# A change to a kernel

A Trainium2 kernel in raw Bass. Each change is traced through the code before it is run; then its result is given, and at the end why.

## The inputs

From the reference program:

~~~python
kernel_name = 'mk_gnn_preln_d1_gnn_r16_673c24'
~~~

The reference program's inputs, by name, type and shape:

~~~text
x: float32 [1024, 512]
src: int32 [16384]
dst: int32 [16384]
L0_gnn_cond: float32 [16, 256, 512]
L0_gnn_bn_w: float32 [512]
L0_gnn_bn_b: float32 [512]
L0_gnn_gcn_in_w: float32 [512, 512]
L0_gnn_gcn_in_b: float32 [512]
L0_gnn_gcn_out_w: float32 [512, 512]
L0_gnn_gcn_out_b: float32 [512]
L0_gnn_Wq: float32 [4, 512, 512]
L0_gnn_Wk: float32 [4, 512, 512]
L0_gnn_Wv: float32 [4, 512, 512]
L0_gnn_Wo: float32 [4, 512, 512]
L0_gnn_ln2_w: float32 [4, 512]
L0_gnn_ln2_b: float32 [4, 512]
L0_gnn_ln3_w: float32 [4, 512]
L0_gnn_ln3_b: float32 [4, 512]
L0_gnn_geglu_w: float32 [4, 512, 4096]
L0_gnn_geglu_b: float32 [4, 4096]
L0_gnn_ffo_w: float32 [4, 2048, 512]
L0_gnn_ffo_b: float32 [4, 512]
~~~

## The kernel

This version passes the check below. Parts that the changes do not touch are left out, as marked.

~~~python
import concourse.bass as bass
from concourse import mybir
from contextlib import ExitStack
def gnn_preln_kernel(
    nc: bass.Bass,
    x: bass.AP,
    src: bass.AP,
    dst: bass.AP,
    condT: bass.AP,
    pieces: bass.AP,
    cols: bass.AP,
    rows: bass.AP,
    out: bass.AP,
):
# ... lines 15 to 22 left out
    P = 128
    N, D = x.shape
    NT, KC = N // P, D // P
# ... lines 26 to 28 left out
    E = src.shape[0] * src.shape[1]
    CHUNKS = E // P
# ... lines 31 to 43 left out
    FIRST_ORDER = (0, 1, 2, 3, 8, 9, 4, 5, 6, 7)
    COL = {"bn_w": 0, "bn_b": 4, "ln2_w": 8, "ln2_b": 24, "ln3_w": 40, "ln3_b": 56, "geglu_b": 72}
    EPS = 1e-5
    FLUSHES = 3
    FLUSH = (CHUNKS + NT - 1) // FLUSHES
    SLOTS = CHUNKS + NT
    RING = 8
    HEAVY, PICKS = 1024.0, 32
    G_FIRST, G_STEP = 15, 14
# ... lines 53 to 61 stand in the diff
    with ExitStack() as ctx:
        def sb(name, shape, dt, where=ctx):
            return where.enter_context(nc.sbuf_tensor(name, shape, dt))
        def sem(name):
            return ctx.enter_context(nc.semaphore(name))
        stage = sb("stage", [P, 2, 1024], f32)
        o_full = sb("o_full", [P, PAIRS, P], f32)
        full = sb("full", [P, 2, D], f32)
        bias_row = sb("bias_row", [P, D], f32)
        cols_sb = sb("cols_sb", [P, cols.shape[1]], f32)
# ... lines 72 to 77 stand in the diff
        rstd = sb("rstd", [P, 1], f32)
        nmx = sb("nmx", [P, 2], f32)
        rsum = sb("rsum", [P, 2], f32)
        rinv = sb("rinv", [P, 2], f32)
        deg = sb("deg", [P, NT], f32)
        dinv = sb("dinv", [P, NT], f32)
        bn = sb("bn", [P, 8], f32)
        x_stats = sb("x_stats", [P, NT, 6], f32)
        x_mv = sb("x_mv", [P, NT, 2], f32)
        x_veps = sb("x_veps", [P, NT], f32)
        x_rstd = sb("x_rstd", [P, NT], f32)
        index = sb("index", [P, 1], f32)
        need = sb("need", [P, 1], f32)
        rows_sum = sb("rows_sum", [P, NT], f32)
        heavy = sb("heavy", [P, NT], f16)
        seat = sb("seat", [P, NT], f32)
        seats = sb("seats", [P, PICKS], f32)
        steps = sb("steps", [P, 32], f32)
        stairs = sb("stairs", [P, 33], f32)
        x_nm = sb("x_nm", [P, NT], f32)
        first_c = sb("first_c", [P, 1], f32)
        start_c = sb("start_c", [P, NT], f32)
        def overlay(*uses):
            made = []
            for use in uses:
                with ExitStack() as where:
                    made.append([sb(*one, where) for one in use])
            big = max(sum(size(one) for one in use) for use in uses)
            ctx.enter_context(nc.sbuf_tensor(f"room_of_{uses[0][0][0]}", [P, big], mybir.dt.int8))
            return made
# ... lines 108 to 112 left out
        (oT_hi, oT_lo), (z2_b, z2_c), (sums_s,) = overlay(
# ... lines 114 to 116 left out
        (h,), (oh_s, oh_d, iota0, iota1, shift, minus, before, ones16, ind, ge, per_col, need_row), (_, raw0) = overlay(
            [("h", [P, NT, D], f32)],
            [("oh_s", [P, RING, P], f16), ("oh_d", [P, RING, HALF], f16), ("iota0", [P, SLOTS + 1], f16),
# ... lines 120 to 122 left out
            [("over_h", [P, 2, 1024], f32), ("raw0", [P, 2, 1024], f32)])
        (w_hi,), (_, dig_h, xs_a) = overlay(
            [("w_hi", [P, 4, KC, D], f32r)],
            [("over_wq_hi", [P, KC, D], f32), ("dig_h", [P, NT, HALF], f32), ("xs_a", [P, NT // 2, D], f32)])
# ... lines 127 to 134 stand in the diff
        (at_lo,), (counts,), (z1, x1), (v_hi, v_lo), (wg_hi, wg_lo), (hs_lo, pick1, lo_c1, xs_c1) = overlay(
            [("at_lo", [P, NT, N], f32r)],
            [("counts", [P, NT, N], f32)],
            [("z1", [P, NT, D], f32), ("x1", [P, NT, D], f32)],
# ... lines 139 to 142 left out
        (x0T,), (oh_s2, oh_d2), (at16,), (kT_hi, kT_lo, pT, xT2_hi), (wf_hi, wf_lo) = overlay(
            [("x0T", [P, KC, N], f32)],
            [("oh_s2", [P, RING, P], f16), ("oh_d2", [P, RING, HALF], f16)],
# ... lines 146 to 149 left out
        (d_low, d_high), (xs_hi,), (pe_, pn, z2, xT2_lo), (f0_hi, f0_lo) = overlay(
            [("d_low", [P, CHUNKS, 32], f16), ("d_high", [P, 32, CHUNKS], f16)],
# ... lines 152 to 155 left out
        (xs_lo,), (z3,), (f1_hi, f1_lo) = overlay(
# ... lines 157 to 159 left out
        (ends_i, low_i, pay, d5, chunk, lane, srt, bank_i), (pick0, lo_c0, xs_c0, later, ones_u), (
            qbd_hi, qbd_lo), (gel, ff) = overlay(
            [("ends_i", [P, 2, CHUNKS], i32), ("low_i", [P, CHUNKS], i32), ("pay", [P, 2, CHUNKS], f32),
             ("d5", [P, 2, CHUNKS], f16), ("chunk", [P, CHUNKS], f32),
             ("lane", [P, CHUNKS], f32), ("srt", [P, 4, SLOTS], f32), ("bank_i", [P, SLOTS], i32)],
# ... lines 165 to 177 left out
        d5_i = dig_l[:, 1, 0:2 * CHUNKS].bitcast(i32).rearrange("p (a n) -> p a n", a=2)
        blk_i = dig_l[:, 2, 0:CHUNKS].bitcast(i32)
        def halves(ap):
            return ap.rearrange("p (n two) -> p n two", two=2)
        def y_place(k):
            return x1[:, 2 * k:2 * k + 2, :].rearrange("p a n -> p (a n)")
        pay_word, lane_of = pay[:, 0, :], pay[:, 1, :]
# ... lines 185 to 192 stand in the diff
        def stairs_by_scalar(c):
            return sum(not stair_by_vector(n) for n in range(c + 1))
        def ring_of(j):
            return (oh_s, oh_d) if j % (2 * RING) < RING else (oh_s2, oh_d2)
# ... lines 197 to 216 left out
        pos, chunk_up = ps[:, 7, 0:CHUNKS], ps[:, 7, CHUNKS:2 * CHUNKS]
# ... lines 218 to 230 left out
        ends_ok, ind_ok, d5_ok, pay_ok = sem("ends_ok"), sem("ind_ok"), sem("d5_ok"), sem("pay_ok")
        col_mm, col_ok, upto_ok, n_mm, need_ok = (sem("col_mm"), sem("col_ok"), sem("upto_ok"), sem("n_mm"),
                                                  sem("need_ok"))
        strip_ok, a_acc = sem("strip_ok"), sem("a_acc")
# ... lines 235 to 241 stand in the diff
        rs, first_rs = sem("rs"), sem("first_rs")
        x_ln, x_rs, x1_ok, x_end_ok = sem("x_ln"), sem("x_rs"), sem("x1_ok"), sem("x_end_ok")
        x0_ok, x0_far, res_ok, x0_mm, x0T_ok = sem("x0_ok"), sem("x0_far"), sem("res_ok"), sem("x0_mm"), sem("x0T_ok")
        bn_ok, bnf_ok, y_far, y_hi, y_lo = sem("bn_ok"), sem("y_far"), sem("bnf_ok"), sem("y_hi"), sem("y_lo")
        c_hi, c_lo, c_near = sem("c_hi"), sem("c_lo"), sem("c_near")
        oh_ok, sign_ok, oh_used, a_hi, a_lo = sem("oh_ok"), sem("sign_ok"), sem("oh_used"), sem("a_hi"), sem("a_lo")
        a_digit, a_low, a_dec = sem("a_digit"), sem("a_low"), sem("a_dec")
        agg_half = sem("agg_half")
        deg_mm, deg_ok, dinv_ok = sem("deg_mm"), sem("deg_ok"), sem("dinv_ok")
        g_mm, xs_ok, xs_hi_ok, xs_lo_ok, agg_mm, gcn_ok = (
            sem("g_mm"), sem("xs_ok"), sem("xs_hi_ok"), sem("xs_lo_ok"), sem("agg_mm"), sem("gcn_ok"))
        w_hi_ok, w_ok = sem("w_hi_ok"), sem("w_ok")
# ... lines 254 to 282 left out
        def attn_place(part, which, half):
            return (w_hi, w_lo)[part][:, which, 2 * half:2 * half + 2, :].rearrange("p k n -> p (k n)")
# ... lines 285 to 332 left out
        def _(sp):
# ... lines 334 to 340 left out
            def piece(n, slot, first=False):
                if not first:
                    sp.wait_ge(w_ok, n - 1)
                sp.dma_start(stage[:, slot, :], pieces[FIRST_ORDER[n]]).then_inc(stage_in[slot], 16)
# ... lines 345 to 347 left out
                piece(n, n % 2)
            for n in range(4, 6):
                piece(n, n % 2)
            sp.wait_ge(oh_used, CHUNKS + FLUSH * FLUSHES)
            sp.dma_start(raw0[:, :, :].rearrange("p a n -> p (a n)"), condT[0].rearrange("p k n -> p (k n)"))\
              .then_inc(raw_in, 16)
            piece(6, 0)
            for n in range(7, FIRST_PIECES):
                piece(n, n % 2)
            sp.wait_ge(picked, 3)
            sp.dma_start(pick_s, bits(pick0[:, :, :].rearrange("p t n -> p (t n)"))).then_inc(low_out, 16)
            sp.dma_start(low_s, bits(lo_c0[0:PICKS, :])).then_inc(low_out, 16)
            sp.wait_ge(w_ok, FIRST_PIECES)
# ... lines 361 to 366 left out
            def counts_back(n):
                s = TAIL_ORDER[2 * n]
                sp.dma_start(bits(at_hi[:, s:s + 2, :].rearrange("p t n -> p (t n)")), at_s[:, s * N:(s + 2) * N])\
                    .then_inc(at_in[n], 16)
            def layer(l, last=False):
                wait_apart(sp, w_ok, FIRST_PIECES + PIECES * l)
# ... lines 373 to 377 left out
                def load_piece(r, at):
                    sp.wait_ge(w_ok, FIRST_PIECES + PIECES * l + r - 1)
# ... lines 380 to 384 left out
                def load_set(q, c):
                    r = set_piece(q, c)
                    place = stage[:, r % 2, :].rearrange("p (b k n) -> p b k n", b=4, k=2)
                    sp.wait_ge(w_ok, FIRST_PIECES + PIECES * l + r - 1)
                    for v in range(2):
                        part = pieces[bass.ds(FIRST_PIECES + PIECES * l + 4 * q - 1, 2)]                            .rearrange("r p (k v n) -> p r k v n", k=2, v=2)[:, :, :, v, c * P:(c + 1) * P]
                        for row in range(2):
                            sp.dma_start(place[:, (1 + row, 3 * row)[v]], part[:, row]).then_inc(set_in[c], 16)
# ... lines 393 to 403 left out
                sp.wait_ge(w_ok, FIRST_PIECES + PIECES * l + DOWN_PIECE[MG - 1] + 1)
# ... lines 405 to 422 left out
            sp.wait_ge(w_ok, FIRST_PIECES + PIECES * L)
            for half, buf in enumerate((xs_a, xs_b)):
# ... lines 425 to 435 left out
        def _(pool):
# ... lines 437 to 444 left out
            pool.iota(iota0[:, :], pattern=[[1, SLOTS + 1]], base=0, channel_multiplier=0,
# ... lines 446 to 451 left out
                      allow_small_or_imprecise_dtypes=True).then_inc(steps_ok, 1)
            pool.memset(shift[:, :], SHIFT).then_inc(const_ok, 1)
            pool.memset(minus[:, :], MINUS).then_inc(const_ok, 1)
# ... lines 455 to 460 stand in the diff
            def w_low(n, slot, hi, lo):
                pool.wait_ge(w_hi_ok, n + 1)
                pool.tensor_tensor(lo, stage[:, slot, :], bits(hi), ALU.subtract).then_inc(w_ok, 1)
            pool.wait_ge(d5_ok, 1)
            pool.wait_ge(iota_ok, 1)
            pool.tensor_tensor(d_low[:, :, :], d5[:, 0, :].unsqueeze(2).broadcast_to([P, CHUNKS, 32]),
                               iota0[:, 0:32].unsqueeze(1).broadcast_to([P, CHUNKS, 32]),
                               ALU.subtract).then_inc(d_low_ok, 1)
            for half in range(2):
                part = slice(half * NT // 2, (half + 1) * NT // 2)
                pool.wait_ge(x_ln, NT * half + NT)
                pool.tensor_scalar(x_veps[:, part], x_mv[:, part, 1], EPS, None, ALU.add).then_inc(x_rs, 1)
# ... lines 473 to 475 left out
                pool.tensor_tensor(x_nm[:, part], x_mv[:, part, 0], x_rstd[:, part], ALU.mult).then_inc(x_rs, 1)
                pool.wait_ge(x_rs, 4 * half + 3)
                pool.tensor_scalar(x_nm[:, part], x_nm[:, part], -1.0, None, ALU.mult).then_inc(x_rs, 1)
                if half == 0:
                    w_low(0, 0, attn_place(0, 0, 0), attn_place(1, 0, 0))
            pool.wait_ge(b_ln, 2 * KC)
            pool.tensor_scalar(x_veps[:, 0:KC], x_mv[:, 0:KC, 1], EPS, None, ALU.add).then_inc(b_rs, 1)
# ... lines 483 to 486 left out
            def zero_q():
                pool.memset(bits(qbd_hi[:, :, :, :]), 0.0).then_inc(qb_zero, 1)
                pool.memset(bits(qbd_lo[:, :, :, :]), 0.0).then_inc(qb_zero, 1)
# ... lines 490 to 495 stand in the diff
                               bits(cond_hi[0][:, 2:4, :].rearrange("p k n -> p (k n)")), ALU.subtract)\
                .then_inc(c_lo, 1)
            first_rsqrt(0)
# ... lines 499 to 501 left out
            for l in range(L):
# ... lines 503 to 535 left out
                def down_low(q):
                    r = DOWN_PIECE[q]
                    w_low(FIRST_PIECES + PIECES * l + r, r % 2, down_place(0, q), down_place(1, q))
                def ahead_low(m):
                    r = AHEAD_PIECE[m]
                    w_low(FIRST_PIECES + PIECES * l + r, r % 2, attn_place(0, m // 2, m % 2), attn_place(1, m // 2, m % 2))
                def set_low(q, c):
# ... lines 543 to 551 left out
                    if full_set:
                        pool.tensor_tensor(lo[:, A21, :], stage[:, r % 2, 0:256], bits(hi[:, A21, :]),
                                           ALU.subtract).then_inc(w_ok, 1)
                    else:
                        pool.tensor_tensor(lo[:, 3:7, :], sums_s[:, :, :], bits(hi[:, 3:7, :]),
                                           ALU.subtract).then_inc(w_ok, 1)
# ... lines 558 to 594 left out
        def _(act):
            def w_high(n, slot, place):
                wait_apart(act, stage_in[slot], 8 * n + (16 if slot == 0 else 8))
                act.activation(place, stage[:, slot, :], ACT.Copy).then_inc(w_hi_ok, 1)
# ... lines 599 to 606 left out
            for b in range(NT):
                last = act.activation(upto[:, b, :], before[:, :], ACT.Identity, scale=deg[:, b:b + 1])
            last.then_inc(upto_ok, 1)
            act.wait_ge(n_mm, 1)
            act.activation(need[0:NT, :], ps[0:NT, 1, 0:1], ACT.Copy, scale=1.0 / P, bias=(P - 1) / 2 / P)\
                .then_inc(need_ok, 1)
            act.wait_ge(need_ok, 1)
            act.activation(need[0:NT, :], need[0:NT, :], ACT.Copy, bias=ROUND).then_inc(need_ok, 1)
            act.wait_ge(need_ok, 2)
            act.activation(need_row[0:NT, :], need[0:NT, 0:1].broadcast_to([NT, P]), ACT.Copy, bias=-ROUND)\
                .then_inc(need_ok, 1)
            def d_apart(first, end):
                for v in range(first, end):
                    last = act.activation(d_high[:, v, :], d5[:, 1, :], ACT.Sign, scale=2.0, bias=steps[:, v:v + 1])
# ... lines 621 to 624 left out
            def z1_of(t):
                act.wait_ge(x_rs, 4)
                act.activation(z1[:, t, :], x1[:, t, :], ACT.Identity, scale=x_rstd[:, t:t + 1],
                               bias=x_nm[:, t:t + 1]).then_inc(x0_ok, 1)
            def x0T_of(t):
                act.wait_ge(x0_mm, t + 1)
                act.activation(x0T[:, :, t * P:(t + 1) * P],
                               ps[:, 4 + t % 4, :].rearrange("p (k n) -> p k n", n=P), ACT.Relu)\
                    .then_inc(x0T_ok, 1)
            def y_high(k):
                act.wait_ge(bn_ok, 3)
                act.activation(yT_hi[:, k, :], x0T[:, k, :], ACT.Identity, scale=bn[:, k:k + 1],
                               bias=bn[:, KC + k:KC + k + 1]).then_inc(y_hi, 1)
            def y_by_scalar(k):
                act.activation(y_place(k), x0T[:, k, :], ACT.Identity, scale=bn[:, k:k + 1],
                               bias=bn[:, KC + k:KC + k + 1]).then_inc(y_far, 1)
# ... lines 641 to 643 left out
            def xs_of_g(t):
                act.wait_ge(g_mm, t + 1)
                act.activation(xs_of(t), ps[:, 4 + t % 4, :], ACT.Identity, scale=dinv[:, t:t + 1])\
                    .then_inc(xs_ok, 1)
                xs_high(t)
            def sign(c):
                if c >= RING:
                    act.wait_ge(oh_used, c - RING + 1)
                act.activation(oh_d[:, c % RING, 0:SLOTS + 1], iota0[:, :], ACT.Sign, scale=-1.0,
                               bias=chunk[:, c:c + 1])\
                    .then_inc(sign_ok, 1)
            def signs(first, end):
                for c in range(first, end):
                    if not stair_by_vector(c):
                        sign(c)
            for n in range(2):
                w_high(n, n, attn_place(0, 0, n))
# ... lines 661 to 675 left out
            for t in range(NT):
                first = G_FIRST + 1 + G_STEP * t
                signs(first, min(first + G_STEP, CHUNKS))
# ... lines 679 to 681 left out
            def a_digits(f):
                def cut_at(t):
                    if f == 2:
                        act.wait_ge(a_acc, t + 1)
                    act.activation(high_of(f, t), ps[:, t, :], ACT.Copy, scale=1 / DIGIT).then_inc(a_digit, 1)
                def high(t):
                    act.wait_ge(a_dec, t + 1)
                    act.activation(at_hi[:, t, :], at16[:, t, :], ACT.Copy, bias=FLUSHES * MID_LOW,
                                   accum_out=rows_sum[:, t:t + 1]).then_inc(a_hi, 1)
                act.wait_ge(oh_used, CHUNKS + FLUSH * (f + 1))
# ... lines 692 to 695 left out
                if f == 2:
                    for t in range(2, NT):
                        high(t)
                    for half in range(2):
                        r = slice(half * NT // 2, (half + 1) * NT // 2)
# ... lines 701 to 731 stand in the diff
            act.wait_ge(agg_half, 1)
            act.wait_ge(raw_in, 16)
            act.wait_ge(at_out, 32)
            for part in range(2):
                cond_high(0, 0, part, raw0)
            act.wait_ge(agg_mm, NT)
            for l in range(L):
# ... lines 739 to 753 left out
                def q_copy(use, p):
                    bank = (X_BANK, Y_BANK)[p % 2] if use else FIRST_BANK[p]
                    act.wait_ge(q_mm, 2 * FIRST * l + FIRST * use + p + 1)
                    act.activation(z3[:, FIRST:2 * FIRST, p * P:(p + 1) * P],
                                   ps[:, bank, :].rearrange("d (t n) -> d t n", n=P), ACT.Copy, scale=Q_SCALE)\
# ... lines 759 to 777 left out
                def x3_high(t):
                    wait_apart(act, t3_mm, NT * l + t + 1)
                    for k in range(KC):
                        last = act.activation(z3[:, t, k * P:(k + 1) * P],
                                              ps[:, T3_BANK[t], k * P:(k + 1) * P], ACT.Identity,
                                              scale=cols_sb[:, bass.ds(COL["ln3_w"] + KC * l + k, 1)],
                                              bias=cols_sb[:, bass.ds(COL["ln3_b"] + KC * l + k, 1)])
# ... lines 785 to 789 left out
                def piece_high(r, place):
                    wait_apart(act, stage_in[r % 2], 16 * (FIRST_PIECES // 2 + LOADS * l + loads(r)))
                    act.activation(place, stage[:, r % 2, :], ACT.Copy).then_inc(w_hi_ok, 1)
                def up_high(r):
                    piece_high(r, up_place(0, 0, r))
                def unit(u, g, p, par, t, last=False, first=False, opens_last=False):
# ... lines 796 to 799 left out
                    for b in range(2):
                        e = act.activation(pe_[:, b, :], ps[:, S_BANK, b * M:(b + 1) * M], ACT.Exp,
                                           bias=nmx[:, b:b + 1], accum_out=rsum[:, b:b + 1])
# ... lines 803 to 874 left out
                def gelu(s):
                    wait_apart(act, u_mm, 6 * l + s + 1)
                    act.activation(gel[:, s % 2, :], ps[:, step_bank(0, 0, s, 1), :], ACT.Gelu,
                                   bias=gate_bias(0, s % 2)).then_inc(gel_ok, 1)
# ... lines 879 to 921 left out
                def set_gelu(q, c, e):
                    n = short_set(l, q, c)
                    wait_apart(act, sum_ok, 5 * n + (3, 5)[e])
                    act.activation(gel[:, e, :], gel[:, e, :], ACT.Gelu, bias=gate_bias(q, c)).then_inc(gel_ok, 1)
                def full_gelu(e):
                    x, y, z, v = set_banks(1, 0)
                    wait_apart(act, u_mm, 6 * l + 5 + e)
                    act.activation(gel[:, e, :], ps[:, (v, y)[e], :], ACT.Gelu, bias=gate_bias(1, 0)).then_inc(gel_ok, 1)
# ... lines 930 to 987 left out
            for t in TAIL_ORDER:
                act.wait_ge(h_ffo, 64 * L - NT + t + 1)
                act.activation(xs_hi[:, t, :], h[:, t, :], ACT.Identity, scale=dinv[:, t:t + 1]).then_inc(xs_hi_ok, 1)
# ... lines 991 to 1000 left out
        def _(dve):
            dve.sem_inc(o_part_ok, 2)
            dve.sem_inc(h_att, 1)
            def norm_stats(k, parts):
# ... lines 1005 to 1011 left out
                dve.tensor_scalar(veps[:, :], mv[:, 1:2], EPS, None, ALU.add).then_inc(ln, 1)
# ... lines 1013 to 1031 left out
            dve.tensor_scalar(pay_half[:, :, 1], ends_i[:, 1, :], 1.0, -0.5, ALU.add, ALU.mult).then_inc(pay_ok, 1)
            dve.tensor_scalar(pay_half[:, :, 0], low_i[:, :], -0.5, None, ALU.mult).then_inc(pay_ok, 1)
# ... lines 1034 to 1056 left out
            dve.tensor_reduce(pos, pos_in.rearrange("p b c -> p c b"), AX.X, ALU.add).then_inc(pos_ok, 1)
            dve.wait_ge(pos_ok, 2)
            dve.tensor_scalar(chunk_up, pos, 1.0 / P, ROUND, ALU.mult, ALU.add).then_inc(pos_ok, 1)
            dve.wait_ge(pos_ok, 3)
            dve.tensor_scalar(chunk[:, :], chunk_up, ROUND, 0.5, ALU.subtract, ALU.add).then_inc(pos_ok, 1)
            dve.wait_ge(pos_ok, 4)
            dve.scalar_tensor_tensor(lane[:, :], chunk[:, :], -float(P), pos, ALU.mult, ALU.add).then_inc(pos_ok, 1)
# ... lines 1064 to 1082 left out
            def batch_scale():
# ... lines 1084 to 1086 left out
                dve.tensor_tensor(sc, x_veps[:, KC:2 * KC], cols_sb[:, COL["bn_w"]:COL["bn_w"] + KC], ALU.mult)\
                    .then_inc(bn_ok, 1)
                dve.wait_ge(bn_ok, 1)
                dve.tensor_tensor(sh, x_mv[:, 0:KC, 0], sc, ALU.mult).then_inc(bn_ok, 1)
                dve.wait_ge(bn_ok, 2)
                dve.tensor_tensor(sh, cols_sb[:, COL["bn_b"]:COL["bn_b"] + KC], sh, ALU.subtract).then_inc(bn_ok, 1)
            def scatter(c):
                if c >= RING:
                    dve.wait_ge(oh_used, c - RING + 1)
                if stair_by_vector(c):
                    dve.tensor_scalar(oh_d[:, c % RING, 0:SLOTS + 1], iota0[:, :], chunk[:, c:c + 1], 2.0,
                                      ALU.is_lt, ALU.mult)
                dve.tensor_scalar(oh_d[:, c % RING, 2 * P:4 * P].bitcast(f32), lane_of, lane[:, c:c + 1],
                                  pay_word[:, c:c + 1], ALU.is_equal, ALU.mult).then_inc(oh_ok, 1)
            def cond_low(n, slot, part, raw):
                wait_apart(dve, c_hi, 2 * n + part + 1)
                place = slice(2 * part, 2 * part + 2)
                dve.tensor_tensor(cond_lo[slot][:, place, :].rearrange("p k n -> p (k n)"), raw[:, part, :],
                                  bits(cond_hi[slot][:, place, :].rearrange("p k n -> p (k n)")), ALU.subtract)\
                    .then_inc(c_lo, 1)
            def xs_low(t):
                dve.wait_ge(xs_hi_ok, t + 1)
                dve.tensor_tensor(xs_lo[:, t, :], xs_of(t), bits(xs_hi[:, t, :]), ALU.subtract).then_inc(xs_lo_ok, 1)
            def first_w_low(n):
                dve.wait_ge(w_hi_ok, n + 1)
                which = max(FIRST_ORDER[n] - 2, 0) // 2
                dve.tensor_tensor(attn_place(1, which, n % 2), stage[:, n % 2, :], bits(attn_place(0, which, n % 2)),
                                  ALU.subtract).then_inc(w_ok, 1)
# ... lines 1115 to 1117 left out
            def y_of(k):
                dve.wait_ge(bn_ok, 3)
                dve.tensor_scalar(y_place(k), x0T[:, k, :], bn[:, k:k + 1], bn[:, KC + k:KC + k + 1], ALU.mult, ALU.add)\
# ... lines 1121 to 1128 left out
            def scatters(first, end):
                for c in range(first, end):
# ... lines 1131 to 1146 left out
            dve.wait_ge(w_ok, 1)
            first_w_low(1)
            for k in range(2, KC):
                y_low(k)
            for c in range(G_FIRST + 1, CHUNKS):
                scatter(c)
                if c == G_FIRST + 6:
                    dve.wait_ge(deg_mm, 1)
                    dve.tensor_scalar(stairs[0:32, 0:32], ps[0:32, 2, 0:32], 0.5, None, ALU.mult).then_inc(stairs_ok, 1)
                    dve.tensor_scalar(stairs[0:32, 32:33], ps[0:32, 2, 0:1], -0.5, None, ALU.mult).then_inc(stairs_ok, 1)
                    dve.wait_ge(stairs_ok, 2)
                    for q in range(4):
                        last = dve.scalar_tensor_tensor(deg[32 * q:32 * q + 32, :], stairs[0:32, q:32:4], 1.0,
                                                        stairs[0:32, q + 1:33:4], ALU.add, ALU.subtract)
                    last.then_inc(deg_ok, 1)
                if c == 40:
                    strips()
                    dve.tensor_scalar(ge[0:NT, :], iota0[0:NT, 0:SLOTS], first_c[0:NT, 0:1], None, ALU.is_ge)\
                        .then_inc(ge_ok, 1)
                if c == 64:
                    dve.wait_ge(ge_mm, 1)
                    dve.tensor_scalar(bank_i[0:1, :], ps[0:1, 3, 0:SLOTS], float(HALF), -float(HALF),
                                      ALU.mult, ALU.add).then_inc(bank_ok, 1)
                if c in range(G_FIRST + G_STEP + 4, CHUNKS, G_STEP):
                    xs_low((c - G_FIRST - G_STEP - 4) // G_STEP)
            to, of, w, upper = (srt[:, n, :] for n in range(4))
            to_1 = pay[:, :, :].rearrange("p a c -> p (a c)")[:, 0:SLOTS]
            dve.wait_ge(oh_used, CHUNKS)
            dve.tensor_copy(to, ps[:, 0, 0:SLOTS]).then_inc(srt_ok, 1)
            dve.tensor_copy(of, ps[:, 1, 0:SLOTS]).then_inc(srt_ok, 1)
            dve.wait_ge(srt_ok, 2)
            dve.tensor_tensor(to_1, ps[:, 0, 1:SLOTS + 1], to, ALU.subtract).then_inc(srt_ok, 1)
            dve.tensor_tensor(of, ps[:, 1, 1:SLOTS + 1], of, ALU.subtract).then_inc(srt_ok, 1)
# ... lines 1180 to 1190 stand in the diff
                if j >= 2 * RING:
                    dve.wait_ge(oh_used, n - 2 * RING + 1)
                if not coded_by_scalar(j):
                    dve.tensor_scalar(s_place[:, slot, :], iota0[:, 0:P], of[:, j:j + 1], w[:, j:j + 1],
                                      ALU.is_equal, ALU.mult)
                dve.tensor_scalar(d_place[:, slot, :], iota1[:, :], to[:, j:j + 1], None, ALU.is_equal)\
                    .then_inc(oh_ok, 1)
            def take_low(f, t):
                dve.wait_ge(a_digit, NT * f + t + 1)
                dve.scalar_tensor_tensor(low_of(f, t), high_of(f, t), -DIGIT, ps[:, t, :],
                                         ALU.mult, ALU.add).then_inc(a_low, 1)
            def add_middle(t):
                dve.wait_ge(a_low, NT + t + 1)
                dve.tensor_tensor(both_of(0, t), both_of(0, t), both_of(1, t), ALU.add).then_inc(a_acc, 1)
            def at_low(t):
                dve.wait_ge(a_hi, t + 1)
                dve.scalar_tensor_tensor(at_lo[:, t, :], at16[:, t, :], FLUSHES * MID_LOW,
                                         bits(at_hi[:, t, :]), ALU.add, ALU.subtract).then_inc(a_lo, 1)
            def add_last(t):
                dve.wait_ge(a_acc, t + 1)
                dve.wait_ge(a_low, NT * FLUSHES - NT + t + 1)
                dve.tensor_tensor(at16[:, t, :], both_of(2, t), both_of(0, t), ALU.add).then_inc(a_dec, 1)
            for j in range(FLUSH * FLUSHES):
# ... lines 1214 to 1222 stand in the diff
                        for t in range(NT):
                            add_middle(t)
            def pick_rows():
                dve.wait_ge(seat_ok, 1)
                dve.wait_ge(iota_ok, 4)
                dve.tensor_tensor(pick[0][:, :, :], seats[:, :].unsqueeze(1).broadcast_to([P, NT, PICKS]),
                                  seat[:, :].unsqueeze(2).broadcast_to([P, NT, PICKS]), ALU.is_equal)\
                    .then_inc(pick_ok, 1)
            def take_picked(use, n):
                dve.wait_ge(pick_mm, 3 * use + n + 1)
# ... lines 1233 to 1239 stand in the diff
                take_low(last, t)
            add_last(1)
            for t in range(4, 6):
                take_low(last, t)
# ... lines 1244 to 1254 left out
            dve.wait_ge(heavy_ok, 1)
            dve.scalar_tensor_tensor(seat[:, :], ps[:, NT - 1, 0:NT], 1.0, heavy[:, :], ALU.add, ALU.mult)\
                .then_inc(seat_ok, 1)
            pick_rows()
# ... lines 1259 to 1265 stand in the diff
                if use:
                    dve.wait_ge(g_mm, NT + t + 1)
                    dve.wait_ge(x1_ok, NT + t + 1)
                    dve.scalar_tensor_tensor(h[:, t, :], ps[:, t, :], dinv[:, t:t + 1], z_end(t),
                                             ALU.mult, ALU.add).then_inc(res_ok, 1)
                else:
                    dve.wait_ge(agg_mm, t + 1)
                    dve.scalar_tensor_tensor(h[:, t, :], ps[:, t, :], dinv[:, t:t + 1], bias_row[:, :],
                                             ALU.mult, ALU.add).then_inc(gcn_ok, 1)
            def hs_low(t):
                dve.wait_ge(xs_hi_ok, NT + TAIL_ORDER.index(t) + 1)
                dve.scalar_tensor_tensor(hs_lo[:, t, :], h[:, t, :], dinv[:, t:t + 1], bits(xs_hi[:, t, :]),
                                         ALU.mult, ALU.subtract).then_inc(xs_lo_ok, 1)
# ... lines 1279 to 1281 left out
            def gcn_end():
                for t in TAIL_ORDER:
                    hs_low(t)
                for t in range(NT):
                    dve.wait_ge(x_end_ok, t + 1)
                    dve.scalar_tensor_tensor(z_end(t), z_end(t), 0.0, x_end(t), ALU.max, ALU.add).then_inc(x1_ok, 1)
                take_picked(1, 0)
                dve.wait_ge(row_in, 16 * (L + 2))
                for t in range(NT):
                    dve.wait_ge(x1_ok, t + 1)
                    dve.tensor_tensor(z_end(t), z_end(t), bias_row[:, :], ALU.add).then_inc(x1_ok, 1)
                dve.wait_ge(w_ok, FIRST_PIECES + PIECES * L)
# ... lines 1294 to 1297 left out
            def z2_of(g, k, place=z2):
                norm_wait(k)
                dve.tensor_scalar(place[:, :], h[:, g, :], mv[:, 0:1], rstd[:, 0:1],
                                  ALU.subtract, ALU.mult).then_inc(z2_ok, 1)
# ... lines 1302 to 1306 left out
            def first_aggregates(use):
# ... lines 1308 to 1311 left out
                dve.tensor_scalar(first_veps, first_mv[:, :, 1], EPS, None, ALU.add).then_inc(first_ln, 1)
            def first_z2(use, tiles):
                if tiles[0] == 0:
                    dve.wait_ge(first_rs, use + 1)
                for t in tiles:
                    dve.tensor_scalar(z2_first[t], h[:, t, :], first_mv[:, t, 0:1], first_rstd[:, t:t + 1],
                                      ALU.subtract, ALU.mult).then_inc(z2_ok, 1)
# ... lines 1319 to 1339 left out
            for l in range(L):
# ... lines 1341 to 1349 left out
                def first_x2_full(k):
                    wait_apart(dve, t2_mm, 2 * FIRST * l + k + 1)
                    dve.tensor_scalar(z3[:, k, :], ps[:, FIRST_BANK[k], :],
                                      cols_sb[:, bass.ds(COL["ln2_w"] + KC * l + k, 1)],
                                      cols_sb[:, bass.ds(COL["ln2_b"] + KC * l + k, 1)],
                                      ALU.mult, ALU.add).then_inc(full2_ok, 1)
# ... lines 1356 to 1442 left out
                def residual(g, k):
                    dve.wait_ge(wo_mm, GROUPS * l + g + 1)
                    dve.tensor_tensor(h[:, g, :], h[:, g, :], ps[:, Y_BANK, :], ALU.add).then_inc(h_att, 1)
                    wait_apart(dve, h_att, GROUPS * l + g + 2)
                    norm_stats(k, [h[:, g, :]])
                def z3_of(g, k):
                    norm_wait(k)
                    dve.tensor_scalar(z3[:, g, :], h[:, g, :], mv[:, 0:1], rstd[:, 0:1],
                                      ALU.subtract, ALU.mult).then_inc(z3_ok, 1)
                    if not (isinstance(g, int) and g >= NT - 2):
                        add_bias(g)
                def add_bias(g):
                    dve.wait_ge(z3_ok, GROUPS * l + g + 1)
                    dve.tensor_tensor(h[:, g, :], h[:, g, :], bias_row[:, :], ALU.add).then_inc(h_bias, 1)
                def up_low(r):
                    n = FIRST_PIECES + PIECES * l + r
                    wait_apart(dve, w_hi_ok, n + 1)
                    dve.tensor_tensor(up_place(1, 0, r), stage[:, r, :], bits(up_place(0, 0, r)), ALU.subtract)\
                        .then_inc(w_ok, 1)
# ... lines 1462 to 1505 left out
                def mlp_step(s):
# ... lines 1507 to 1509 left out
                    dve.scalar_tensor_tensor(ff[:, s % 2, :], ps[:, step_bank(0, 0, s, 0), :], value_bias(0, s % 2),
                                             gel[:, s % 2, :], ALU.add, ALU.mult).then_inc(ff_ok, 1)
                def t_sums(part, which):
                    for n in which:
                        a, b, after = {1: (12, 11, 0), 3: (22, 12, 0), 2: (22, 11, 1), 4: (21, 22, 3)}[n]
                        wait_apart(dve, x3_ok, 2 + NT * l + (NT - 1, NT)[part])
                        if after:
                            dve.wait_ge(t_ok, 8 * l + 4 * part + after)
# ... lines 1518 to 1527 left out
                def weight_sums(q, c):
# ... lines 1529 to 1533 left out
                    dve.wait_ge(w_ok, FIRST_PIECES + PIECES * l + before_it + 1)
                    dve.tensor_tensor(s1, a21, a22, ALU.add).then_inc(s_ok, 1)
# ... lines 1536 to 1540 left out
                def set_first(q, c):
# ... lines 1542 to 1545 left out
                    dve.tensor_tensor(pre, ps[:, y, :], pre, ALU.add).then_inc(sum_ok, 1)
                    dve.wait_ge(block_mm, 7 * n + 3)
                    dve.wait_ge(sum_ok, 5 * n + 1)
                    dve.tensor_tensor(pre_5, ps[:, z, :], pre, ALU.add).then_inc(sum_ok, 1)
                    dve.wait_ge(block_mm, 7 * n + 4)
                    dve.wait_ge(sum_ok, 5 * n + 2)
                    dve.tensor_tensor(gel[:, 0, :], ps[:, v, :], pre_5, ALU.add).then_inc(sum_ok, 1)
                def set_last(q, c):
# ... lines 1554 to 1561 left out
                    dve.tensor_tensor(ff[:, 0, :], ps[:, z, :], gel[:, 0, :], ALU.mult).then_inc(ff_ok, 1)
                    dve.wait_ge(block_mm, 7 * n + 7)
                    dve.tensor_tensor(gel[:, 1, :], ps[:, v, :], pre, ALU.add).then_inc(sum_ok, 1)
                    dve.wait_ge(f_ok, e + 2)
                    dve.wait_ge(gel_ok, e + 2)
                    dve.scalar_tensor_tensor(ff[:, 1, :], ps[:, x, :], value_bias(q, c), gel[:, 1, :],
                                             ALU.add, ALU.mult).then_inc(ff_ok, 1)
                def full_set(e):
# ... lines 1570 to 1573 left out
                    dve.scalar_tensor_tensor(ff[:, e, :], ps[:, (z, x)[e], :], value_bias(1, 0), gel[:, e, :],
                                             ALU.add, ALU.mult).then_inc(ff_ok, 1)
# ... lines 1576 to 1629 left out
                if l < L - 1:
                    r = AHEAD_PIECE[MG - 1]
                    wait_apart(dve, w_hi_ok, FIRST_PIECES + PIECES * l + r + 1)
                    dve.tensor_tensor(attn_place(1, 3, 1), stage[:, r % 2, :], bits(attn_place(0, 3, 1)),
                                      ALU.subtract).then_inc(w_ok, 1)
# ... lines 1635 to 1637 left out
        def _(pe):
            def product(bank, steps, first=True, last=True):
                n = len(steps)
                for i, (l_hi, l_lo, r_hi, r_lo) in enumerate(steps):
                    pe.matmul(bank, l_hi, r_hi, start=(first and i == 0), stop=False)
                    pe.matmul(bank, l_hi, r_lo, start=False, stop=False)
                    end = pe.matmul(bank, l_lo, r_hi, start=False, stop=(last and i == n - 1))
                return end
# ... lines 1646 to 1674 left out
            def g_product(t, bank, ks=range(KC)):
# ... lines 1676 to 1678 left out
                if ks.stop == KC:
                    last.then_inc(g_mm, 1)
# ... lines 1681 to 1684 left out
            for c in range(CHUNKS):
                pe.wait_ge(sign_ok, stairs_by_scalar(c))
                pe.wait_ge(oh_ok, c + 1)
                codes = halves(oh_d[:, c % RING, 2 * P:4 * P])
                for a in range(2):
                    last = pe.matmul(ps[:, a, 0:SLOTS + 1], codes[:, :, 1 - a], oh_d[:, c % RING, 0:SLOTS + 1],
                                     start=(c == 0), stop=(c == CHUNKS - 1))
                last.then_inc(oh_used, 1)
# ... lines 1693 to 1695 left out
                if c == G_FIRST:
                    pe.wait_ge(d_oh_ok, 1)
                    pe.wait_ge(d_apart_ok, 2)
                    for e in range(CHUNKS):
                        last = pe.matmul(ps[0:32, 2, 0:32], d_low[:, e, :], d_high[:, :, e], start=(e == 0),
                                         stop=(e == CHUNKS - 1))
# ... lines 1702 to 1706 left out
                if c in range(G_FIRST, G_FIRST + G_STEP * NT, G_STEP):
                    t = (c - G_FIRST) // G_STEP
                    if t == 0:
                        pe.wait_ge(y_lo, KC)
                        pe.wait_ge(w_ok, 2)
# ... lines 1712 to 1717 left out
            def open_sums(f):
                for t in range(NT):
                    if f:
                        pe.wait_ge(a_low, NT * f - NT + t + 1)
                    pe.matmul(ps[:, t, :], minus[:, :], shift[:, :], start=True, stop=(f > 0))
# ... lines 1723 to 1729 stand in the diff
            pe.wait_ge(bank_ok, 1)
            pe.wait_ge(const_ok, 6)
            for j in range(FLUSH * FLUSHES):
                if j % FLUSH == 0:
                    open_sums(j // FLUSH)
                if j % RING == 0:
                    _, at = nc.values_load_multi_w_load_instructions(
                        bank_i[0:1, j:j + RING], engines=[mybir.EngineType.PE], min_val=0, max_val=N // P * HALF - HALF,
                        skip_runtime_bounds_check_because="a count of blocks, 1 to 8, times 512 less 512")
# ... lines 1739 to 1745 stand in the diff
            def aggregate():
                spare = NT - 1
                early = 5
                def one(s, t):
                    r = slice(t * P, (t + 1) * P)
                    pe.matmul(ps[:, t, :], at_hi[:, s, r], xs_hi[:, s, :], start=(s == 0 and t != spare), stop=False)
                    return pe.matmul(ps[:, t, :], at_hi[:, s, r], xs_lo[:, s, :], start=False,
                                     stop=(s == NT - 1 and t >= early))
                def half(t, which):
                    for s in range(which * NT // 2, (which + 1) * NT // 2):
# ... lines 1756 to 1760 left out
                def has(s):
                    pe.wait_ge(a_hi, s + 1)
                    pe.wait_ge(xs_lo_ok, s + 1)
                def free(t):
                    pe.wait_ge(a_low, NT * FLUSHES - NT + t + 1)
# ... lines 1766 to 1813 left out
            for l in range(L):
# ... lines 1815 to 1819 left out
                def v_product(u, mc, slot, bank=V_BANK):
                    if u is not None:
# ... lines 1822 to 1887 left out
                def wo_product(g):
                    pe.wait_ge(o_ok, g + 1)
                    if g == GROUPS * l:
                        pe.wait_ge(w_ok, PIECES * l + FIRST_PIECES)
# ... lines 1892 to 1928 left out
                def full_product():
                    x, y, z, v = set_banks(1, 0)
                    pe.wait_ge(w_ok, FIRST_PIECES + PIECES * l + set_piece(1, 0) + 1)
# ... lines 1932 to 1939 left out
                def set_product(q, c):
# ... lines 1941 to 1945 left out
                    pe.wait_ge(w_ok, FIRST_PIECES + PIECES * l + set_piece(q, c) + 1)
# ... lines 1947 to 1968 left out
                def unit(u, g, p, par, t, last=False, first=False, opens_last=False):
# ... lines 1970 to 1975 left out
                    if p == 3 and last:
                        pe.wait_ge(w_ok, FIRST_PIECES + PIECES * l + 2)
# ... lines 1978 to 2017 left out
                pe.wait_ge(w_ok, PIECES * l + FIRST_PIECES - (2 if l else 0))
# ... lines 2019 to 2037 left out
                def down_product(q):
                    pe.wait_ge(w_ok, FIRST_PIECES + PIECES * l + DOWN_PIECE[q] + 1)
# ... lines 2040 to 2080 left out
            def scaled(s, part):
                pe.wait_ge((xs_hi_ok, xs_lo_ok)[part], NT + TAIL_ORDER.index(s) + 1)
# ... lines 2083 to 2122 left out
            pe.wait_ge(w_ok, FIRST_PIECES + PIECES * L)
# ... lines 2124 to 2126 left out
def _arrays(inputs):
# ... lines 2128 to 2130 left out
    P, L = 128, a["Wq"].shape[0]
# ... lines 2132 to 2142 left out
    cond = a["cond"].reshape(8, 512, 4, P).transpose(0, 3, 2, 1)
# ... lines 2144 to 2163 left out
~~~

## The check

Each version is built for the chip and then run in the instruction-level simulator with its race detector on. The run must end, and the outputs must be finite and agree with the reference within bounds. A version can fail by a data race, a semaphore race, a deadlock, NaN or inf, wrong values, a read of memory that it has not written, or a refusal by the build. The simulator fills memory that was never written with NaN and refuses most reads of bytes that still belong to an earlier tile.

## Change 1, to the kernel above

~~~diff
--- before.py
+++ after.py
@@ -53,9 +53,11 @@
     DIGIT, MID_LOW, MID_HIGH = 5776.0, 2880.0, 2880.0
     SHIFT, MINUS = 545.0, -238.5
     ROUND = 1.5 * 2.0 ** 23
+    FAR = 2.0 ** 14
+    DECODE_AT = 11
     Q_SCALE = 0.125
     assert NT == GROUPS and L * 32 == 128 and FLUSH * FLUSHES == CHUNKS + NT - 1 and CHUNKS == P
-    assert MID_LOW == MID_HIGH
+    assert MID_LOW == MID_HIGH and FAR > 2 * DIGIT and FAR * (2 * P) < 2.0 ** 24
     assert (E + N) * (1 + 2.0 ** -8) < HEAVY * (PICKS - 1)
     assert P * SHIFT * MINUS == -(MID_LOW + DIGIT * MID_HIGH) and FLUSH * P + 1 <= 2 * MID_LOW + 1
     assert (FLUSH * P + 1) * DIGIT - DIGIT * MID_HIGH - MID_LOW < 2.0 ** 24 and MID_LOW + DIGIT * MID_HIGH < 2.0 ** 24
@@ -72,6 +74,7 @@
         ident = sb("ident", [P, P], f32)
         mhalf = sb("mhalf", [P, NT], f32)
         exp_table = sb("exp_table", [P, 1], f32)
+        digit_c = sb("digit_c", [P, 1], f32)
         stats = sb("stats", [P, 2, 6], f32)
         mv = sb("mv", [P, 2], f32)
         veps = sb("veps", [P, 1], f32)
@@ -127,8 +130,9 @@
         (w_lo,), (_, dig_l, xs_b) = overlay(
             [("w_lo", [P, 4, KC, D], f32r)],
             [("over_wq_lo", [P, KC, D], f32), ("dig_l", [P, NT, HALF], f32), ("xs_b", [P, NT // 2, D], f32)])
-        (at_hi,), cond, xT3 = overlay(
+        (at_hi,), (far,), cond, xT3 = overlay(
             [("at_hi", [P, NT, N], f32r)],
+            [("far", [P, 2, RING - 2, P], f32)],
             [(f"cond{s}_{part}", [P, KC, 2 * M], f32r) for s in range(2) for part in ("hi", "lo")],
             [(f"xT3{s}_{part}", [P, KC, HALF], f32r) for s in range(2) for part in ("hi", "lo")])
         cond_hi, cond_lo, xT3_hi, xT3_lo = cond[0::2], cond[1::2], xT3[0::2], xT3[1::2]
@@ -185,8 +189,16 @@
         pay_half = halves(pay_word.bitcast(f16))
         minus_of = ends_i[:, :, :].rearrange("p a c -> p (a c)")[:, 0:SLOTS].bitcast(f32)
         def coded_by_scalar(j):
-            return j % 3 > 0
-        def codes_by_scalar(j):
+            return 0 < j % RING < RING - 1
+        def batch_of(j):
+            return [n for n in range(FLUSH * FLUSHES) if coded_by_scalar(n)
+                    and (n // RING, n // FLUSH) == (j // RING, j // FLUSH)]
+        def batches(f):
+            made = [batch_of(j) for j in range(FLUSH * f, FLUSH * (f + 1)) if coded_by_scalar(j)]
+            return [b for n, b in enumerate(made) if n == 0 or b != made[n - 1]]
+        def batch_number(j):
+            return sum(b[0] <= j for f in range(FLUSHES) for b in batches(f)) - 1
+        def apart_by_scalar(j):
             return sum(coded_by_scalar(n) for n in range(j + 1))
         def stair_by_vector(c):
             return c > G_FIRST and (c - G_FIRST) % (G_STEP // 2) == 0
@@ -235,7 +247,7 @@
         start_mm, start_ok, rank_mm, pos_ok = sem("start_mm"), sem("start_ok"), sem("rank_mm"), sem("pos_ok")
         heavy_ok, order_mm, seat_ok, pick_ok, pick_mm, picked = (
             sem("heavy_ok"), sem("order_mm"), sem("seat_ok"), sem("pick_ok"), sem("pick_mm"), sem("picked"))
-        code_ok, square_ok = sem("code_ok"), sem("square_ok")
+        code_ok, far_ok, apart_ok = sem("code_ok"), sem("far_ok"), sem("apart_ok")
         ge_ok, ge_mm, bank_ok, srt_ok = sem("ge_ok"), sem("ge_mm"), sem("bank_ok"), sem("srt_ok")
         d_apart_ok, steps_ok, stairs_ok, d_low_ok, d_oh_ok, b_ln, b_rs = sem("d_apart_ok"), sem("steps_ok"), sem("stairs_ok"), sem("d_low_ok"), sem("d_oh_ok"), sem("b_ln"), sem("b_rs")
         ln, first_ln = sem("ln"), sem("first_ln")
@@ -455,6 +467,7 @@
             pool.iota(seats[:, :], pattern=[[1, PICKS]], base=1, channel_multiplier=0,
                       allow_small_or_imprecise_dtypes=True).then_inc(iota_ok, 1)
             pool.memset(ones_u[:, :], 1.0).then_inc(const_ok, 1)
+            pool.memset(digit_c[:, :], DIGIT).then_inc(far_ok, 1)
             def rsqrt(k):
                 pool.wait_ge(ln, 3 * k + 3)
                 pool.tensor_tensor(rstd[:, :], veps[:, :], mhalf[:, 0:1], ALU.pow).then_inc(rs, 1)
@@ -490,6 +503,13 @@
             def first_rsqrt(use):
                 pool.wait_ge(first_ln, (2 * FIRST + 1) * (use + 1))
                 pool.tensor_tensor(first_rstd, first_veps, mhalf[:, 0:FIRST], ALU.pow).then_inc(first_rs, 1)
+            for f in range(FLUSHES - 1):
+                pool.wait_ge(g_mm, NT)
+                pool.wait_ge(xs_lo_ok, NT)
+                pool.wait_ge(a_low, NT * f + 1)
+                for n in range(2 * f + 2, 2 * f + 4):
+                    which = max(FIRST_ORDER[n] - 2, 0) // 2
+                    w_low(n, n % 2, attn_place(0, which, n % 2), attn_place(1, which, n % 2))
             w_low(9, 1, attn_place(0, 2, 1), attn_place(1, 2, 1))
             pool.wait_ge(c_hi, 2)
             pool.tensor_tensor(cond_lo[0][:, 2:4, :].rearrange("p k n -> p (k n)"), raw0[:, 1, :],
@@ -701,31 +721,36 @@
                         act.wait_ge(a_hi, r.stop)
                         act.dma_start(at_s[:, r.start * N:r.stop * N], bits(at_hi[:, r, :].rearrange("p t n -> p (t n)")))\
                             .then_inc(at_out, 16)
-            def code_square(j):
-                if j >= 2 * RING:
-                    act.wait_ge(oh_used, CHUNKS + j - 2 * RING + 1)
-                act.activation(ring_of(j)[0][:, j % RING, :], iota0[:, 0:P], ACT.Square, bias=minus_of[:, j:j + 1])\
-                    .then_inc(square_ok, 1)
-            def code_weigh(j):
-                place = ring_of(j)[0][:, j % RING, :]
-                act.wait_ge(square_ok, codes_by_scalar(j))
-                act.activation(place, place, ACT.Relu, scale=-DIGIT, bias=srt[:, 2, j:j + 1])\
+            def code_apart(j):
+                batch, n = batch_of(j), batch_number(j)
+                if n >= 2 and j == batch[0]:
+                    act.wait_ge(code_ok, n - 1)
+                act.activation(far[:, n % 2, j - batch[0], :], iota0[:, 0:P], ACT.Abs, scale=FAR,
+                               bias=minus_of[:, j:j + 1]).then_inc(apart_ok, 1)
+            def code_weigh(batch):
+                first, end, n = batch[0], batch[-1] + 1, batch_number(batch[0])
+                if end > 2 * RING:
+                    act.wait_ge(oh_used, CHUNKS + end - 2 * RING)
+                act.wait_ge(apart_ok, apart_by_scalar(end - 1))
+                act.activation(ring_of(first)[0][:, first % RING:first % RING + end - first, :],
+                               far[:, n % 2, 0:end - first, :], ACT.Relu, scale=-1.0, bias=digit_c[:, 0:1])\
                     .then_inc(code_ok, 1)
-            act.wait_ge(srt_ok, 9)
+            act.wait_ge(srt_ok, 10)
+            act.wait_ge(far_ok, 1)
+            code_apart(batches(0)[0][0])
             for f in range(FLUSHES):
-                coded = [j for j in range(FLUSH * f, FLUSH * (f + 1)) if coded_by_scalar(j)]
-                code_square(coded[0])
-                for j, ahead in zip(coded, coded[1:]):
-                    code_square(ahead)
-                    code_weigh(j)
-                    if f == 1 and j == coded[len(coded) // 2]:
-                        for n in range(2, 4):
-                            w_high(n, n % 2, attn_place(0, 0, n % 2))
-                code_weigh(coded[-1])
-                if f == FLUSHES - 1:
-                    act.wait_ge(xs_lo_ok, NT)
-                    for n in range(4, 6):
-                        w_high(n, n % 2, attn_place(0, (FIRST_ORDER[n] - 2) // 2, n % 2))
+                after = [b[0] for b in batches(f)[1:]] + ([batches(f + 1)[0][0]] if f < FLUSHES - 1 else [None])
+                for batch, ahead in zip(batches(f), after):
+                    for j in batch[1:]:
+                        code_apart(j)
+                    if ahead is not None:
+                        code_apart(ahead)
+                    code_weigh(batch)
+                if f < FLUSHES - 1:
+                    if f:
+                        act.wait_ge(xs_lo_ok, NT)
+                    for n in range(2 * f + 2, 2 * f + 4):
+                        w_high(n, n % 2, attn_place(0, max(FIRST_ORDER[n] - 2, 0) // 2, n % 2))
                 a_digits(f)
             for n in range(6, FIRST_PIECES):
                 w_high(n, n % 2, attn_place(0, (FIRST_ORDER[n] - 2) // 2, n % 2))
@@ -1180,11 +1205,12 @@
             dve.wait_ge(srt_ok, 4)
             dve.tensor_scalar(upper, to_1, HALF + 1.0, None, ALU.is_ge).then_inc(srt_ok, 1)
             dve.tensor_scalar(w, to_1, 1.0, None, ALU.is_ge).then_inc(srt_ok, 1)
+            dve.tensor_scalar(minus_of, of, -FAR, DIGIT, ALU.mult, ALU.add).then_inc(srt_ok, 1)
             dve.wait_ge(srt_ok, 6)
             dve.scalar_tensor_tensor(to, upper, -float(HALF), to_1, ALU.mult, ALU.add).then_inc(srt_ok, 1)
             dve.scalar_tensor_tensor(w, upper, DIGIT - 1.0, w, ALU.mult, ALU.add).then_inc(srt_ok, 1)
-            dve.wait_ge(srt_ok, 8)
-            dve.tensor_scalar(minus_of, of, -1.0, None, ALU.mult).then_inc(srt_ok, 1)
+            dve.wait_ge(srt_ok, 9)
+            dve.tensor_tensor(minus_of, minus_of, w, ALU.subtract).then_inc(srt_ok, 1)
             def one_hots(j):
                 n, slot = CHUNKS + j, j % RING
                 s_place, d_place = ring_of(j)
@@ -1214,9 +1240,7 @@
                 one_hots(j)
                 if j == 1:
                     xs_low(NT - 1)
-                if j in (80, 83):
-                    first_w_low(2 + (j - 80) // 3)
-                if j >= FLUSH and j % FLUSH == 2 * RING - 1:
+                if j >= FLUSH and j % FLUSH == DECODE_AT:
                     for t in range(NT):
                         take_low(j // FLUSH - 1, t)
                     if j // FLUSH == 2:
@@ -1233,7 +1257,6 @@
                 out = lo_c[use][0:PICKS, (n - 1) * HALF:n * HALF] if n else xs_c[use][0:PICKS, :]
                 dve.tensor_copy(out, ps[0:PICKS, NT - 1, :]).then_inc(picked, 1)
             last = FLUSHES - 1
-            first_w_low(4)
             take_low(last, 0)
             add_last(0)
             for t in range(1, 4):
@@ -1259,7 +1282,8 @@
             for t in range(3, NT):
                 at_low(t)
             for n in range(3):
-                first_w_low(5 + n)
+                if n:
+                    first_w_low(5 + n)
                 take_picked(0, n)
             first_w_low(8)
             def gcn_out(use, t):
@@ -1723,7 +1747,7 @@
                     if f == 0:
                         at = 3 * P - t % 4 * P
                         pe.matmul(ps[:, t, :], one_of[t // 4], strip[:, at:at + HALF], start=False, stop=True)
-            pe.wait_ge(srt_ok, 8)
+            pe.wait_ge(srt_ok, 9)
             pe.wait_ge(strip_ok, 3)
             pe.wait_ge(xs_ok, NT)
             pe.wait_ge(deg_ok, 1)
@@ -1739,7 +1763,7 @@
                 n, slot = CHUNKS + j, j % RING
                 s_place, d_place = ring_of(j)
                 if coded_by_scalar(j):
-                    pe.wait_ge(code_ok, codes_by_scalar(j))
+                    pe.wait_ge(code_ok, batch_number(j) + 1)
                 pe.wait_ge(oh_ok, n + 1)
                 pe.matmul(sums[:, bass.ds(at[j % RING], HALF)], s_place[:, slot, :], d_place[:, slot, :],
                           start=False, stop=False, skip_group_check=True).then_inc(oh_used, 1)
~~~

### Trace

1. Hunks in order.
- Constants: FAR = 16384 and DECODE_AT = 11.
- `digit_c` is [P,1] f32.
- `far` [P,2,6,128] f32 (6144 bytes) overlays the 32 KiB `at_hi` room.
- Slots 1..6 of each ring of 8 become scalar-coded, in batches.
- Semaphore `square_ok` goes; `far_ok` and `apart_ok` come.
- Pool sets `digit_c` and takes over `w_low` for n = 2..5.
- ACT codes with Abs then Relu into `oh_s`/`oh_s2`, and moves `w_high` 2..5 earlier.
- DVE changes `minus_of` and the `srt_ok` counts.
- DVE drops `first_w_low` 2, 3, 4 and 5, and decodes at slot 11.
- PE waits `srt_ok` 9 and `batch_number(j) + 1`.

2. Is the new code value right? The bias is `-FAR*of + DIGIT - w`. At i = of, Abs gives 5776 - w, and Relu(DIGIT - that) gives w, for w = 0, 1 or 5776. One place away Abs is at least 16384 - 5776 = 10608, so Relu gives 0. The products stay below 2^24, so f32 is exact. Scale and bias are f32, and the bias and `digit_c` are [P,1] pointers, which the Trainium skill's ScalarE page allows. The value is correct.

3. Do the `srt_ok` counts cover their operands? Two copies give 2 and two subtracts give 4. `upper`, `w` and `minus_of` give 5, 6 and 7. The wait at 6 covers `upper` and `w` (DVE is strict FIFO). `to` and `w` give 8 and 9. `wait_ge(srt_ok, 9)` covers `w` and the first `minus_of`, and the last subtract gives 10. ACT waits 10; PE waits 9, after `to` and `w`. All counts agree.

4. Batches, with FLUSH = 45. The first is 1..6 (n=0), then 9..14 (n=1), then 17..22 (n=2). The boundary splits 41..44 from 45,46, and 89 from 90..94. The last is 129..134. For 17..22, end = 23 and the wait is `oh_used >= CHUNKS + 7`, which releases slots of j = 1..6. That suits the two rings of 8 slots, 16 in all. `code_apart(17)` waits `code_ok >= 1`, so weigh 0 has finished reading `far[:,0]`. `apart_by_scalar(22)` = 18 equals the Abs count through 22, and the ahead element adds only more. PE for j = 17 waits `code_ok >= 3`. No slot is reused early.

5. Can `far` meet `at_hi`? `high(t)` waits `a_dec`, which follows the last `take_low`, hence `oh_used` for all 135, hence every `code_ok`. That closes the later side. Whether unprinted lines use the room earlier is not seen; no printed line shows such a use.

6. Does the schedule stall? PE at j = 45 opens sums and waits `a_low` through 8. DVE decodes at j = 56, whose one-hot needs `oh_used >= CHUNKS + 41`; PE has done 45. ACT before `a_digits(0)` needs pieces 2 and 3, loaded at `w_ok` 1 and 2, both long met. In f = 1 `w_high(4)` needs piece 4, loaded at `w_ok` 3, which is Pool's `w_low(2)`, released by `a_low >= 1` at DVE j = 56. `w_high(5)` needs `w_low(3)`, equally free. Pool's f = 1 pair waits `a_low >= 9`, at DVE j = 101. No cycle appears.

7. Are the new low destinations free? n = 2,3 write `attn_place(1,0,*)`, the old first weights; Pool waits `g_mm` NT. n = 4,5 write which = 3, the `xs_b` room; Pool waits `xs_lo_ok` NT, and `xs_low` itself follows `xs_hi_ok`. ACT waits `xs_lo_ok` before n = 4. These close.

8. Who now increments `w_ok`? Pool does 0, DVE does 1, Pool does 2..5, DVE does 6..8, Pool does 9. At 0/1 the code orders the hand-over: `dve.wait_ge(w_ok, 1)` precedes `first_w_low(1)`. At 1/2 Pool waits `xs_lo_ok` NT, which DVE posts after `first_w_low(1)`. Each of these hand-overs is tied.

9. Is the hand-over from 5 (Pool) to 6 (DVE) tied? `first_w_low(6)` waits only `w_hi_ok >= 7`. That needs `w_high(6)`, hence piece 6, for which SP waits `w_ok >= 5`: lows 0..4 only. ACT order gives `w_high(5)` before `w_high(6)`, but this says nothing of Pool's `w_low(5)`. Pool's next printed instruction after `w_low(5)` is `w_low(9)`, so no other signal leaves Pool between them. The removed `first_w_low(5)` on DVE formerly gave the order by FIFO; the new `if n:` skips it, with no `wait_ge(w_ok, 6)` in its place.

10. Does a wait fall between? SP's `piece(7, 1)` waits `w_ok >= 6`, meant as lows 0..5 done, since slot 1 of `stage` holds piece 5. With lows 0..4 done the count is 5. Either Pool's low 5 or DVE's low 6 makes it 6. In the second case piece 7 is written into `stage[:,1,:]` while Pool may still read it for low 5. So one threshold can be met by two different increments, with nothing ordering them. Typical timing favours Pool, which is released near j = 101, but that is time and not an edge.

11. Is the 8/9 pair the same shape? `w_low(9)` can precede `first_w_low(8)`, but piece 9 waits `w_ok >= 8` and the next printed threshold is FIRST_PIECES = 10, needing both. SP waits for 10 before its later waits on `w_ok`, so that pair is harmless, unlike 5/6 with its threshold at 6.

12. Weighing: values, `srt_ok`, batches, ring reuse and liveness hold. Whether unprinted lines use the `far` room earlier is not seen. The fault followed to the end is the unordered pair of `w_ok` increments around SP's wait for 6. The underlying danger is overwriting `stage` slot 1, but in the usual timing the data stay right, and the ambiguity of the wait should be met first. The forecast is a semaphore race.

Verdict before the run: it fails with a semaphore race (chance of passing: 14 in 100).

### Result

The version failed with a semaphore race.

~~~text
SemaphoreRace: DVE (I-6474) increments semaphore 197:w_ok from 6 to 7 and is not ordered after SP (I-73)'s wait for it >= 6, which can be met by Pool (I-829) (incremented it to 6) and also by this update: on hardware the wait may pass after either.
~~~

## Trying a fix

Steps 9 and 10 found this fault: DVE I-6474 is `first_w_low(6)`, Pool I-829 is `w_low(5)`, and SP I-73 is the wait for `w_ok` 6 before piece 7. DVE must itself wait for 6, replacing the FIFO order lost with `first_w_low(5)`.

~~~diff
--- before.py
+++ after.py
@@ -1282,4 +1282,5 @@
             for t in range(3, NT):
                 at_low(t)
+            dve.wait_ge(w_ok, 6)
             for n in range(3):
                 if n:
~~~

Lows 0 to 5 alone can bring `w_ok` to 6, so DVE's next increment now follows every increment that SP's wait counts. Low 5 needs `a_low` 9, `w_hi_ok` 6 and pieces loaded earlier, none of which depends on the DVE lines after the new wait, so no cycle appears. Low 9 follows SP's wait for 8. The remaining risk is a later fault hidden by this one, in lines not printed; a pass is likely. Chance of passing: 85 in 100.

The patched version passed the check.

The check confirms that the race is gone with no deadlock; the patch was not run on a chip. It cures the fault: DVE's lows 6 to 8 now follow the six increments that SP's wait counts. "DVE must itself wait" is too narrow: ACT could wait for 6 before `w_high(6)`, on which low 6 depends. The chosen place also makes `take_picked(0, 0)` wait for low 5, which the fault did not require.

## Why change 1 failed

For a wait for at least a count, an increment that the wait did not count is safe if it is ordered after the wait, or after the increments that the wait counted. DVE's low 6 had neither order. Before the change DVE did lows 1 to 8 in program order, so low 6 followed low 5.

By the code a chip would be exposed too: met by low 6 instead, the wait lets piece 7 overwrite `stage[:, 1, :]` while Pool may still read piece 5 for low 5. Not run.

The trace in hindsight. The forecast was right. Step 9 decided it, by finding no edge from Pool's `w_low(5)` to DVE's `first_w_low(6)`; step 10 named the wait and both increments. The result bears out step 10's expectation that Pool raises the count to 6 first in the run, and step 12's that the ambiguous wait is what gets reported. Step 5 left open whether unprinted lines use the `far` room earlier; the patched version keeps that overlay and passed, so in the simulator that doubt did not bite. Step 11's unordered 8/9 pair is also unchanged in the patched version and drew no report.

To carry over. When some increments of a shared counting semaphore move to another engine, check each wait on it against the increments that the wait does not count: each is safe if it is ordered after the wait, or after the increments that the wait counted. Here the load of piece 6, rightly gated at 5 for its own slot of `stage`, did not order low 6 after low 5.
